# Graph network layer: edge-weighted aggregation, layer norm and segment-softmax attention

A Trainium2 kernel in raw Bass, and a series of changes to it. Each change is traced through the code, then its result is given.

The first loop gathers one value per edge, builds one-hot matrices on DVE and lets PE sum 512-edge chunks into `psA`, which DVE adds to `acc`; a layer norm then leaves `x1`. The second loop runs `NC` chunks: Pool gathers rows of `x1_dram` into eight `XS` slots, PE transposes them into `psX`, ACT copies them to `XT`, and PE forms scores in `psS` or `psS1`. DVE keeps a running negated maximum, ACT takes the exponentials into `Pm`, and one trip later PE transposes them into `psT`, DVE copies that to `PT`, and `weigh` multiplies it with `XS` into `psV`. A further-visit loop handles chunks that span several windows. Counting semaphores, some seeded with 1, order the engines, and in the second loop `vv` is the chunk number counted from 1.

## The inputs

The reference program's inputs, by name, type and shape:

~~~text
x: float32 [6250, 64]
src: int32 [200000]
dst: int32 [200000]
edge_attr3_2x64: float32 [200000, 2, 64]
L1_gnn_Wq: float32 [4, 64, 64]
L1_gnn_Wk: float32 [4, 64, 64]
L1_gnn_Wv: float32 [4, 64, 64]
L1_gnn_Wout: float32 [64, 64]
~~~

## The kernel

This version passes the check below.

~~~python
from contextlib import ExitStack
import numpy as np
import concourse.bass as bass
from concourse import mybir
ALU = mybir.AluOpType
ACT = mybir.ActivationFunctionType
F32 = mybir.dt.float32
I32 = mybir.dt.int32
AX_X = mybir.AxisListType.X
P = 128
CPP = 4
CH = P * CPP
BETA, GAMMA = 0.2, 0.95
MASKED = -1.0e30
NO_MAX = 1.0e25
FMAX = 3.4028234663852886e38
def gnn_resnorm_kernel(nc, x, src, dst, edge, Wq, Wk, Wv, Wout, out):
    N, D = x.shape
    E = src.shape[0]
    H = Wq.shape[0]
    NB = -(-N // P)
    NPAD = NB * P
    GN = P // H // 2
    NG = NPAD // GN
    NW = NG // 2
    WPB = P // (2 * GN)
    HP = P // 2
    D2 = 2 * D
    EW = D2 + 1
    FULL = E // CH
    TAIL = (E - FULL * CH) // CPP
    S1 = 6
    S2 = 8
    SB = 4
    NC = -(-(FULL + 1) // S2) * S2
    EPAD = NC * CH
    TP_ = NC // CPP
    assert FULL % S1 == 0 and TAIL > 0 and (E - FULL * CH) % CPP == 0 and NC % CPP == 0
    UG = -(-NB // 4)
    LAST = N - (NB - 1) * P
    ctx = ExitStack()
    with ctx:
        def sb(name, shape, dt=F32):
            return ctx.enter_context(nc.sbuf_tensor(name, shape, dt))
        def pb(name):
            return ctx.enter_context(nc.psum_tensor(name, [P, 512], F32))
        def sem(name):
            return ctx.enter_context(nc.semaphore(name))
        src_pad = nc.dram_tensor("src_pad", [EPAD], I32, kind="Internal").ap()
        dst_pad = nc.dram_tensor("dst_pad", [EPAD], I32, kind="Internal").ap()
        zmax_dram = nc.dram_tensor("zmax_dram", [NPAD, 1], F32, kind="Internal").ap()
        x1_dram = nc.dram_tensor("x1_dram", [NPAD, D], F32, kind="Internal").ap()
        visits_dram = nc.dram_tensor("visits_dram", [3, NC], I32, kind="Internal").ap()
        big = sb("big", [P, (NW + 1) * P])
        node_ids = big[:, 0:NPAD]
        acc = big[:, NPAD:NPAD + NB * EW]
        t0 = NPAD + NB * EW
        dst_all = big[0:TP_, t0:t0 + CPP * CH]
        dst_low = big[0:TP_, t0 + CPP * CH:t0 + 2 * CPP * CH]
        U = big[0:D, :]
        t1 = t0 + 2 * CPP * CH
        tmp = big[:, t1:t1 + NB * D]
        t2 = t1 + NB * D
        e_sb = [big[:, t2 + k * CPP * EW:t2 + (k + 1) * CPP * EW].rearrange("p (c e) -> p c e", c=CPP) for k in range(S1)]
        t3 = t2 + S1 * CPP * EW
        dst_raw = big[0:TP_, t3:t3 + CPP * CH].bitcast(I32)
        assert t3 + CPP * CH <= NW * P
        x1 = sb("x1", [P, NB * D])
        x1v = x1[:, :].rearrange("p (b d) -> p b d", d=D)
        tmpv = tmp[:, :].rearrange("p (b d) -> p b d", d=D)
        stat = sb("stat", [P, 4 * NB])
        ident = sb("ident", [P, P])
        lohi = sb("lohi", [TP_, 4 * CPP])
        lohi_i = sb("lohi_i", [TP_, 12 * CPP], I32)
        visits = sb("visits", [1, 3 * NC], I32)
        pads = sb("pads", [1, 2 * (EPAD - E)], I32)
        wv = sb("wv", [D, H, D])
        wo = sb("wo", [D, D])
        A = sb("A", [D, H, D])
        dst_i = [sb(f"dst_i{k}", [P, CPP], I32) for k in range(S1)]
        dst_f = [sb(f"dst_f{k}", [P, CPP]) for k in range(S1)]
        idx1 = [sb(f"idx1_{k}", [P, CPP], I32) for k in range(S1)]
        zm = [sb(f"zm{k}", [P, CPP]) for k in range(S1)]
        hot = [sb(f"hot{k}", [P, 2, P]) for k in range(2)]
        O = sb("O", [P, (NW + 1) * D])
        l_st = sb("l_st", [P, NW + 1])
        nm_st = sb("nm_st", [P, NW + 1])
        XS = sb("XS", [P, S2 * CPP * D])
        idx2 = [sb(f"idx2_{k}", [P, CPP], I32) for k in range(S2)]
        dst_b = [sb(f"dst_b{k}", [96, CH], I32) for k in range(SB)]
        XT = [sb(f"XT{k}", [96, CH]) for k in range(2)]
        wq, wk, wqT, wkT = (XT[k][0:D, a:a + H * D].rearrange("f (h d) -> f h d", h=H) for k in range(2) for a in (0, H * D))
        Ubuf = [sb(f"Ubuf{k}", [96, P]) for k in range(3)]
        win_ids = sb("win_ids", [96, NG])
        row_j = sb("row_j", [96, 2])
        Pm = sb("Pm", [P, CH])
        PT = sb("PT", [P, CH])
        PmX = sb("PmX", [P, CH])
        PTX = PmX
        curX = sb("curX", [P, 1])
        nm_oldX = sb("nm_oldX", [P, 1])
        rmaxX = sb("rmaxX", [P, 1])
        alphaX = sb("alphaX", [P, 1])
        rsumX = sb("rsumX", [P, 1])
        rmax = sb("rmax", [P, 1])
        cur = sb("cur", [P, 1])
        nm_old = sb("nm_old", [P, 1])
        alpha = sb("alpha", [P, 2])
        rsum = sb("rsum", [P, 2])
        OT = PT[0:D, :]
        aggT = Pm[0:D, 0:P]
        eqm = Pm[0:D, P:2 * P].bitcast(mybir.dt.uint32)
        psA, psS, psS1, psT, psV, psX, psM, psN = (
            pb(n) for n in ("psA", "psS", "psS1", "psT", "psV", "psX", "psM", "psN"))
        psSc = (psS, psS1)
        s_pads, s_padc, s_x, s_w, s_dall, s_zT, s_zc, s_zd, s_vst, s_vld = (
            sem(n) for n in ("pads_set", "pads_copied", "x_loaded", "w_loaded", "dst_all_loaded", "zT_done",
                             "zT_copied", "zmax_stored", "visits_stored", "visits_loaded"))
        s_const, s_init, dch, s_act = (sem(n) for n in ("constants", "initialised", "vector_chain", "act_stage"))
        ld1 = [sem(f"edges_loaded{k}") for k in range(S1)]
        lx1 = [sem(f"idx1_loaded{k}") for k in range(S1)]
        zg = [sem(f"zmax_gathered{k}") for k in range(S1)]
        head1, q_done, hot_a, hot_b, used_a, used_b, added = (
            sem(n) for n in ("head1", "q_done", "hot_a", "hot_b", "used_a", "used_b", "added"))
        s_wT, s_wTc, s_A, s_Ac = (sem(n) for n in ("wT", "wT_copied", "A_done", "A_copied"))
        s_x1, s_x1d, s_xT, s_xTc, s_up, s_uc = (
            sem(n) for n in ("x1_ready", "x1_stored", "xT_done", "xT_copied", "U_done", "U_copied"))
        gather_steps, turn_steps = sem("gather_steps"), sem("turn_steps")
        ld2 = [sem(f"dst2_loaded{k}") for k in range(SB)]
        lx2 = [sem(f"idx2_loaded{k}") for k in range(S2)]
        xg = [sem(f"x1_gathered{k}") for k in range(S2)]
        (head2, tx_done, xt_done, s_done, mask_done, u_done, tp_done, pt_done, pv_done, upd, max_done, dst_conv,
         cur_done, exp_done, al_done, nm_kept, nm_taken) = (
            sem(n) for n in ("head2", "tx_done", "xt_done", "s_done", "mask_done", "u_done", "tp_done", "pt_done",
                             "pv_done", "upd", "max_done", "dst_converted", "cur_done", "exp_done", "al_done", "nm_kept", "nm_taken"))
        (x_mask, x_u, x_s, x_max, x_nm, x_cur, x_kept, x_exp, x_tp, x_pt, x_pv, x_upd) = (
            sem(n) for n in ("x_mask", "x_u", "x_s", "x_max", "x_nm", "x_cur", "x_kept", "x_exp", "x_tp", "x_pt",
                             "x_pv", "x_upd"))
        s_on, s_ot, s_otc, s_ag, s_agc, s_y, s_yc, s_fin, s_out = (
            sem(n) for n in ("O_scaled", "OT_done", "OT_copied", "agg_done", "agg_copied", "y_done", "y_added",
                             "fin_ready", "out_stored"))
        edge_v = edge[0:FULL * CH].rearrange("(s p c) a d -> s p c (a d)", p=P, c=CPP)
        tail_v = edge[FULL * CH:E].rearrange("(p c) a d -> p c (a d)", c=CPP)
        src_v = src_pad.rearrange("(s p c) -> s p c", p=P, c=CPP)
        dst_v = dst_pad.rearrange("(s p c) -> s p c", p=P, c=CPP)
        dst_rows = dst_pad.rearrange("(s e) -> s e", e=CH)
        def xs(slot, c):
            return XS[:, (slot * CPP + c) * D:(slot * CPP + c + 1) * D]
        OTs = tmp[0:D, :]
        block = ctx.enter_context(nc.Block())
        @block.sync
        def _(sp):
            RW = 16
            sp.dma_start(src_pad[0:E].rearrange("(a b) -> a b", a=RW), src.rearrange("(a b) -> a b", a=RW)).then_inc(s_padc, 16)
            sp.dma_start(dst_pad[0:E].rearrange("(a b) -> a b", a=RW), dst.rearrange("(a b) -> a b", a=RW)).then_inc(s_padc, 16)
            sp.wait_ge(s_x, 16)
            sp.dma_start(x1v[:, 0:NB - 1, :], x[0:(NB - 1) * P, :].rearrange("(b p) d -> p b d", p=P)).then_inc(s_x, 16)
            sp.dma_start(x1v[0:LAST, NB - 1, :], x[(NB - 1) * P:N, :]).then_inc(s_x, 16)
            sp.wait_ge(s_pads, 2)
            sp.dma_start(dst_pad[E:EPAD].rearrange("(a b) -> a b", a=1), pads[0:1, 0:EPAD - E]).then_inc(s_padc, 16)
            sp.dma_start(src_pad[E:EPAD].rearrange("(a b) -> a b", a=1), pads[0:1, EPAD - E:]).then_inc(s_padc, 16)
            for t, w in ((wq, Wq), (wk, Wk), (wv, Wv)):
                sp.dma_start(t[:, :, :], w.rearrange("h f d -> f h d")).then_inc(s_w, 16)
            sp.dma_start(wo[:, :], Wout).then_inc(s_w, 16)
            sp.wait_ge(s_padc, 64)
            sp.dma_start(dst_raw[:, :], dst_pad.rearrange("(p n) -> p n", p=TP_)).then_inc(s_dall, 16)
            sp.wait_ge(s_zc, 1)
            sp.dma_start(zmax_dram.rearrange("(b p) o -> b (p o)", p=P), PT[0:NB, 0:P]).then_inc(s_zd, 16)
            sp.wait_ge(s_vst, 1)
            for r in range(3):
                sp.dma_start(visits_dram[r].rearrange("(p k) -> p k", k=CPP),
                             lohi_i[:, (9 + r) * CPP:(10 + r) * CPP]).then_inc(s_vst, 16)
            sp.wait_ge(s_vst, 49)
            sp.dma_start(visits[0:1, :], visits_dram.rearrange("r n -> (r n)").rearrange("(a n) -> a n", a=1)).then_inc(s_vld, 16)
            def load1(c, k):
                sp.wait_ge(head1, c + 3)
                if isinstance(c, int):
                    sp.dma_start(e_sb[k][0:TAIL, :, 0:D2], tail_v).then_inc(ld1[k], 16)
                    sp.dma_start(dst_i[k][:, :], dst_v[c]).then_inc(ld1[k], 16)
                    sp.dma_start(idx1[k][:, :], src_v[c]).then_inc(lx1[k], 16)
                else:
                    sp.dma_start(e_sb[k][:, :, 0:D2], edge_v[bass.ds(c, 1)].rearrange("s p c d -> (s p) c d")).then_inc(ld1[k], 16)
                    sp.dma_start(dst_i[k][:, :], dst_v[bass.ds(c, 1)].rearrange("s p c -> (s p) c")).then_inc(ld1[k], 16)
                    sp.dma_start(idx1[k][:, :], src_v[bass.ds(c, 1)].rearrange("s p c -> (s p) c")).then_inc(lx1[k], 16)
            with sp.Fori(0, FULL // S1) as i:
                for k in range(S1):
                    load1(i * S1 + k, k)
            load1(FULL, 0)
            sp.wait_ge(s_x1, 1)
            sp.dma_start(x1_dram.rearrange("(b p) d -> p b d", p=P), x1v[:, :, :]).then_inc(s_x1d, 16)
            with sp.Fori(0, NC // S2) as i:
                for k in range(S2):
                    c = i * S2 + k
                    sp.wait_ge(head2, c + 3)
                    sp.dma_start(idx2[k][:, :], src_v[bass.ds(c, 1)].rearrange("s p c -> (s p) c")).then_inc(lx2[k], 16)
                    sp.wait_ge(head2, c + (3 + S2 - SB))
                    sp.dma_start(dst_b[k % SB][D:96, :], dst_rows[bass.ds(c, 1), :].broadcast_to([2 * GN, CH])).then_inc(ld2[k % SB], 16)
            sp.wait_ge(head2, NC + 3)
            sp.dma_start(dst_b[0][D:96, :], dst_rows[0:1, :].broadcast_to([2 * GN, CH])).then_inc(ld2[0], 16)
            sp.wait_ge(s_fin, 1)
            sp.dma_start(out[0:(NB - 1) * P, :].rearrange("(b p) d -> p b d", p=P), tmpv[:, 0:NB - 1, :]).then_inc(s_out, 16)
            sp.dma_start(out[(NB - 1) * P:N, :], tmpv[0:LAST, NB - 1, :]).then_inc(s_out, 16)
            sp.wait_ge(s_out, 32)
        @block.gpsimd
        def _(pool):
            pool.memset(pads[0:1, 0:EPAD - E], -1).then_inc(s_pads, 1)
            pool.memset(pads[0:1, EPAD - E:], 0).then_inc(s_pads, 1)
            pool.memset(ident[:, :], 1.0).then_inc(s_const, 1)
            pool.wait_ge(s_const, 1)
            pool.affine_select(out=ident[:, :], in_=ident[:, :], compare_op=ALU.is_equal, fill=0.0, base=0,
                               pattern=[[-1, P]], channel_multiplier=1).then_inc(s_const, 1)
            pool.wait_ge(s_const, 2)
            pool.iota(node_ids, [[1, NPAD]], base=0, channel_multiplier=0,
                      allow_small_or_imprecise_dtypes=True).then_inc(s_const, 1)
            pool.wait_ge(s_const, 3)
            pool.iota(win_ids[D:96, :], [[GN, NG]], base=0, channel_multiplier=0,
                      allow_small_or_imprecise_dtypes=True).then_inc(s_const, 1)
            pool.wait_ge(s_const, 4)
            pool.iota(row_j[D:96, :], [[0, 2]], base=0, channel_multiplier=1,
                      allow_small_or_imprecise_dtypes=True).then_inc(s_const, 1)
            pool.wait_ge(s_const, 5)
            for t in Ubuf:
                last = pool.memset(t[:, :], MASKED)
            last.then_inc(s_const, 1)
            pool.wait_ge(s_const, 6)
            for t in Ubuf:
                mask_w = t[D:96, :].rearrange("j (g h n) -> j g h n", g=2, h=H)
                last = pool.affine_select(out=mask_w, in_=mask_w, compare_op=ALU.is_equal, fill=0.0, base=0,
                                          pattern=[[-GN, 2], [0, H], [-1, GN]], channel_multiplier=1)
            last.then_inc(s_const, 1)
            pool.wait_ge(s_const, 7)
            def gather1(c, k, i):
                pool.wait_ge(head1, c + 3)
                pool.wait_ge(lx1[k], i * 16 + 16)
                pool.sem_inc(gather_steps, 1)
                for j in range(CPP):
                    pool.indirect_dma_start(zm[k][:, j:j + 1], None, zmax_dram,
                                            bass.IndirectOffsetOnAxis(ap=idx1[k][:, j:j + 1], axis=0)).then_inc(zg[k], 16)
            pool.wait_ge(s_zd, 16)
            with pool.Fori(0, FULL // S1) as i:
                for k in range(S1):
                    gather1(i * S1 + k, k, i)
            gather1(FULL, 0, FULL // S1)
            pool.wait_ge(s_x1d, 16)
            with pool.Fori(0, NC // S2) as i:
                for k in range(S2):
                    pool.wait_ge(head2, i * S2 + (k + 3))
                    pool.wait_ge(lx2[k], i * 16 + 16)
                    pool.sem_inc(gather_steps, 1)
                    for j in range(CPP):
                        pool.indirect_dma_start(xs(k, j), None, x1_dram,
                                                bass.IndirectOffsetOnAxis(ap=idx2[k][:, j:j + 1], axis=0)).then_inc(xg[k], 16)
            pool.wait_ge(head2, NC + 3)
            for j in range(CPP):
                pool.indirect_dma_start(xs(0, j), None, x1_dram,
                                        bass.IndirectOffsetOnAxis(ap=idx2[0][:, j:j + 1], axis=0)).then_inc(xg[0], 16)
        @block.vector
        def _(dve):
            links = [0]
            def link(ins):
                links[0] += 1
                ins.then_inc(dch, 1)
                dve.wait_ge(dch, links[0])
            link(dve.memset(x1v[:, NB - 1, :], 0.0))
            dve.sem_inc(s_x, 16)
            dve.memset(acc, 0.0)
            for k in range(S1):
                dve.memset(e_sb[k][:, :, :], 1.0)
            dve.memset(psA[:, :], 0.0)
            dve.memset(O[:, :], 0.0)
            dve.memset(l_st[:, :], 0.0)
            dve.memset(nm_st[:, :], NO_MAX)
            dve.memset(Pm[:, :], 0.0)
            dve.memset(XS[:, (S2 - 1) * CPP * D:], 0.0)
            dve.memset(cur[:, :], NO_MAX)
            dve.memset(rsum[:, :], 0.0)
            dve.memset(U[:, NW * P:(NW + 1) * P], 0.0)
            link(dve.memset(alpha[:, :], 1.0))
            for s in (used_a, used_b, added, nm_kept, pt_done, pv_done, upd, exp_done, al_done, x_upd):
                dve.sem_inc(s, 1)
            dve.sem_inc(head1, S1)
            dve.sem_inc(head2, S2)
            dve.wait_ge(s_x, 48)
            link(dve.tensor_reduce(stat[:, 0:NB], x1v[:, :, :], AX_X, ALU.max))
            link(dve.tensor_scalar(stat[:, NB:2 * NB], stat[:, 0:NB], GAMMA, None, ALU.mult))
            dve.sem_inc(s_zT, 1)
            dve.wait_ge(s_zT, 2)
            dve.tensor_copy(PT[0:NB, 0:P], psM[0:NB, 0:P]).then_inc(s_zc, 1)
            dve.wait_ge(s_dall, 16)
            link(dve.tensor_copy(dst_all, dst_raw[:, :]))
            link(dve.tensor_scalar(dst_low, dst_all, 0.0, float(NPAD), ALU.is_lt, ALU.mult))
            link(dve.tensor_tensor(dst_low, dst_low, dst_all, ALU.add))
            c4 = CPP
            link(dve.tensor_reduce(lohi[:, 0:c4], dst_all.rearrange("p (k e) -> p k e", e=CH), AX_X, ALU.max))
            link(dve.tensor_reduce(lohi[:, c4:2 * c4], dst_low.rearrange("p (k e) -> p k e", e=CH), AX_X, ALU.min))
            link(dve.tensor_scalar(lohi[:, 2 * c4:3 * c4], lohi[:, 0:c4], 0.0, None, ALU.max))
            link(dve.tensor_tensor(lohi[:, 3 * c4:4 * c4], lohi[:, c4:2 * c4], lohi[:, 2 * c4:3 * c4], ALU.min))
            link(dve.tensor_copy(lohi_i[:, 0:2 * c4], lohi[:, 2 * c4:4 * c4]))
            def col(k):
                return lohi_i[:, k * c4:(k + 1) * c4]
            link(dve.tensor_scalar(lohi_i[:, 2 * c4:4 * c4], lohi_i[:, 0:2 * c4], GN.bit_length() - 1, None, ALU.logical_shift_right))
            link(dve.tensor_scalar(lohi_i[:, 4 * c4:6 * c4], lohi_i[:, 0:2 * c4], P.bit_length() - 1, None, ALU.logical_shift_right))
            link(dve.tensor_tensor(col(6), col(2), col(3), ALU.subtract))
            link(dve.tensor_scalar(col(7), col(6), 1, None, ALU.logical_shift_right))
            link(dve.tensor_scalar(col(11), col(7), 1.0, None, ALU.add))
            link(dve.tensor_scalar(col(6), col(3), 1, None, ALU.logical_shift_right))
            link(dve.tensor_tensor(col(7), col(3), col(6), ALU.subtract))
            link(dve.scalar_tensor_tensor(out=col(8), in0=col(6), scalar=256.0, in1=col(7), op0=ALU.mult, op1=ALU.add))
            link(dve.scalar_tensor_tensor(out=col(10), in0=col(11), scalar=65536.0, in1=col(8), op0=ALU.mult, op1=ALU.add))
            link(dve.tensor_tensor(col(6), col(4), col(5), ALU.subtract))
            link(dve.tensor_scalar(col(7), col(5), 256.0, 1.0, ALU.mult, ALU.add))
            link(dve.tensor_tensor(col(9), col(6), col(7), ALU.add))
            dve.sem_inc(s_vst, 1)
            dve.wait_ge(s_vld, 16)
            dve.wait_ge(s_const, 7)
            even = win_ids[D:96, :].rearrange("j (w g) -> j w g", g=2)[:, :, 0]
            odd = win_ids[D:96, :].rearrange("j (w g) -> j w g", g=2)[:, :, 1]
            link(dve.tensor_scalar(row_j[D:96, 1:2], row_j[D:96, 0:1], float(GN), -2.0 * GN, ALU.is_ge, ALU.mult))
            link(dve.scalar_tensor_tensor(out=row_j[D:96, 1:2], in0=row_j[D:96, 1:2], scalar=float(GN),
                                          in1=row_j[D:96, 0:1], op0=ALU.add, op1=ALU.add))
            link(dve.tensor_scalar(even, even, row_j[D:96, 0:1], None, ALU.add))
            link(dve.tensor_scalar(odd, odd, row_j[D:96, 1:2], None, ALU.add))
            v = dve.alloc_register("visit")
            w = dve.alloc_register("window")
            wp = dve.alloc_register("window_before")
            hi = dve.alloc_register("windows")
            dve.reg_mov(v, 1)
            dve.reg_mov(wp, 0)
            def add_before(wpv, vv):
                dve.wait_ge(used_b, vv)
                dve.wait_ge(added, vv)
                o = acc[:, bass.ds(wpv * EW, EW)]
                dve.tensor_tensor(o, o, psA[:, 0:EW], ALU.add).then_inc(added, 1)
            def chunk1(c, k, i):
                code = dve.value_load(visits[0:1, bass.ds(c, 1)], min_val=1, max_val=256 * NW)
                dve.sem_inc(head1, 1)
                dve.wait_ge(ld1[k], i * 32 + 32)
                dve.tensor_copy(dst_f[k][:, :], dst_i[k][:, :]).then_inc(dst_conv, 1)
                dve.wait_ge(zg[k], i * (16 * CPP) + 16 * CPP)
                for j in range(CPP):
                    last = dve.scalar_tensor_tensor(out=e_sb[k][:, j, 0:D], in0=e_sb[k][:, j, D:D2],
                                                    scalar=zm[k][:, j:j + 1], in1=e_sb[k][:, j, 0:D],
                                                    op0=ALU.mult, op1=ALU.add)
                last.then_inc(q_done, 1)
                dve.wait_ge(dst_conv, c + 1)
                dve.reg_alu(w, code, 8, ALU.logical_shift_right)
                dve.reg_alu(hi, code, 255, ALU.bitwise_and)
                with dve.Fori(0, dve.snap(hi, min_val=1, max_val=NB)):
                    wv = dve.snap(w, min_val=0, max_val=NB - 1)
                    wpv = dve.snap(wp, min_val=0, max_val=NB - 1)
                    vv = dve.snap(v, min_val=1)
                    ids = node_ids[:, bass.ds(wv * P, P)].unsqueeze(1).broadcast_to([P, 2, P])
                    for half, (free, made) in enumerate(((used_a, hot_a), (used_b, hot_b))):
                        dve.wait_ge(free, vv)
                        dve.tensor_tensor(hot[half][:, :, :], ids,
                                          dst_f[k][:, 2 * half:2 * half + 2].unsqueeze(2).broadcast_to([P, 2, P]),
                                          ALU.is_equal).then_inc(made, 1)
                    add_before(wpv, vv)
                    dve.reg_mov(wp, w)
                    dve.reg_add(w, w, 1)
                    dve.reg_add(v, v, 1)
            with dve.Fori(0, FULL // S1) as i:
                for k in range(S1):
                    chunk1(i * S1 + k, k, i)
            chunk1(FULL, 0, FULL // S1)
            add_before(dve.snap(wp, min_val=0, max_val=NB - 1), dve.snap(v, min_val=1))
            dve.wait_ge(added, dve.snap(v, min_val=1) + 1)
            accv = acc.rearrange("p (b e) -> p b e", e=EW)
            sum_q, sum_e, deg = accv[:, :, 0:D], accv[:, :, D:D2], accv[:, :, D2:EW]
            link(dve.tensor_scalar(sum_e, sum_e, 1e-6, None, ALU.add))
            link(dve.reciprocal(tmpv[:, :, :], sum_e))
            link(dve.tensor_tensor(tmpv[:, :, :], tmpv[:, :, :], sum_q, ALU.mult))
            link(dve.tensor_scalar(deg, deg, 0.5, None, ALU.is_gt))
            link(dve.tensor_scalar(tmp[:, :], tmp[:, :], 1.0 - BETA, None, ALU.mult))
            link(dve.scalar_tensor_tensor(out=tmp[:, :], in0=x1[:, :], scalar=BETA - 1.0, in1=tmp[:, :],
                                          op0=ALU.mult, op1=ALU.add))
            link(dve.tensor_tensor(tmpv[:, :, :], tmpv[:, :, :], deg.broadcast_to([P, NB, D]), ALU.mult))
            link(dve.scalar_tensor_tensor(out=x1[:, :], in0=x1[:, :], scalar=2.0, in1=tmp[:, :],
                                          op0=ALU.mult, op1=ALU.add))
            def layer_norm(o, n_act):
                s = stat[:, 0:NB]
                m = stat[:, NB:2 * NB]
                link(dve.tensor_reduce(s, x1v[:, :, :], AX_X, ALU.add))
                link(dve.tensor_scalar(m, s, 1.0 / D, None, ALU.mult))
                link(dve.tensor_tensor(x1v[:, :, :], x1v[:, :, :], m.unsqueeze(2).broadcast_to([P, NB, D]), ALU.subtract))
                link(dve.tensor_tensor(tmp[:, :], x1[:, :], x1[:, :], ALU.mult))
                link(dve.tensor_reduce(s, tmpv[:, :, :], AX_X, ALU.add))
                link(dve.tensor_scalar(m, s, 1.0 / D, 1e-5, ALU.mult, ALU.add))
                dve.sem_inc(s_act, 1)
                dve.wait_ge(s_act, n_act)
                link(dve.reciprocal(s, stat[:, 2 * NB:3 * NB]))
                return dve.tensor_tensor(o, x1v[:, :, :], s.unsqueeze(2).broadcast_to([P, NB, D]), ALU.mult)
            layer_norm(x1v[:, :, :], 2).then_inc(s_x1, 1)
            HALVES = (slice(0, HP), slice(HP, P))
            def table(c):
                return dve.value_load(visits[0:1, bass.ds(c + NC, 1)], min_val=65536, max_val=(NW + 1) * 65536)
            ra, rb = dve.alloc_register("first_group"), dve.alloc_register("scratch")
            def group_ids(code):
                dve.reg_alu(ra, code, 255, ALU.bitwise_and)
                dve.reg_alu(rb, code, 8, ALU.logical_shift_right)
                dve.reg_alu(rb, rb, 255, ALU.bitwise_and)
                dve.reg_add(ra, ra, rb)
                return win_ids[D:96, bass.ds(dve.snap(ra, min_val=0, max_val=NG - 1), 1)]
            def mask(k, ids, s):
                dve.tensor_scalar(XT[k % 2][D:96, :].rearrange("j (c p) -> j c p", c=CPP),
                                  dst_b[k % SB][D:96, :].rearrange("j (p c) -> j c p", c=CPP),
                                  ids, None, ALU.not_equal).then_inc(s, 1)
            def update(cols, al, rs, ps, done):
                for half, cw in zip(HALVES, cols):
                    ls = l_st[half, bass.ds(cw, 1)]
                    dve.scalar_tensor_tensor(out=ls, in0=ls, scalar=al[half], in1=rs[half], op0=ALU.mult, op1=ALU.add)
                for half, cw in zip(HALVES, cols):
                    o = O[half, bass.ds(cw * D, D)]
                    last = dve.scalar_tensor_tensor(out=o, in0=o, scalar=al[half], in1=ps[half, 0:D],
                                                    op0=ALU.mult, op1=ALU.add)
                last.then_inc(done, 1)
            cc = dve.alloc_register("chunk")
            code_r = dve.alloc_register("table")
            col_r = [[dve.alloc_register(f"column{g}{q}") for g in range(2)] for q in range(2)]
            xv = dve.alloc_register("further_visit")
            xa = dve.alloc_register("further_group")
            xc = [dve.alloc_register(f"further_column{g}") for g in range(2)]
            dve.reg_mov(cc, 1)
            dve.reg_mov(xv, 1)
            for r in (*col_r[0], *col_r[1]):
                dve.reg_mov(r, 0)
            dve.reg_mov(code_r, table(0))
            dve.wait_ge(ld2[0], 16)
            mask(0, group_ids(code_r), mask_done)
            def finish(vv):
                dve.wait_ge(tp_done, vv)
                dve.wait_ge(pv_done, vv)
                dve.tensor_copy(PT[:, :], psT[:, :]).then_inc(pt_done, 1)
            def finish_update(q, vv, cols):
                dve.wait_ge(pv_done, vv + 1)
                dve.wait_ge(al_done, vv)
                dve.wait_ge(upd, vv)
                update(cols, alpha[:, q:q + 1], rsum[:, q:q + 1], psV, upd)
            with dve.Fori(0, NC // S2) as i:
                for k in range(S2):
                    c = i * S2 + k
                    q = k % 2
                    vv = dve.snap(cc, min_val=1)
                    dve.reg_alu(col_r[q][0], code_r, 255, ALU.bitwise_and)
                    dve.reg_alu(hi, code_r, 16, ALU.logical_shift_right)
                    dve.reg_alu(col_r[q][1], code_r, 8, ALU.logical_shift_right)
                    dve.reg_alu(col_r[q][1], col_r[q][1], 255, ALU.bitwise_and)
                    now = tuple(dve.snap(r, min_val=0, max_val=NW) for r in col_r[q])
                    before = tuple(dve.snap(r, min_val=0, max_val=NW) for r in col_r[1 - q])
                    finish(vv)
                    dve.wait_ge(al_done, vv)
                    dve.wait_ge(nm_kept, vv)
                    dve.sem_inc(head2, 1)
                    for half, cw in zip(HALVES, now):
                        last = dve.tensor_copy(nm_old[half, :], nm_st[half, bass.ds(cw, 1)])
                    last.then_inc(nm_taken, 1)
                    nxt = table(c + 1) if k < S2 - 1 else dve.value_load(
                        visits[0:1, bass.ds(i * S2 + (k + 1 + NC), 1)], min_val=1, max_val=(NW + 1) * 65536)
                    dve.wait_ge(s_done, vv)
                    dve.tensor_reduce(rmax[:, :], psSc[q][:, :], AX_X, ALU.max).then_inc(max_done, 1)
                    dve.wait_ge(max_done, vv)
                    dve.wait_ge(nm_taken, vv)
                    dve.scalar_tensor_tensor(out=cur[:, :], in0=rmax[:, :], scalar=-1.0, in1=nm_old[:, :],
                                             op0=ALU.mult, op1=ALU.min).then_inc(cur_done, 1)
                    dve.reg_mov(code_r, nxt)
                    dve.wait_ge(ld2[(k + 1) % SB], i * (16 * S2 // SB) + 16 * ((k + 1) // SB + 1))
                    mask(k + 1, group_ids(code_r), mask_done)
                    for half, cw in zip(HALVES, now):
                        last = dve.scalar_tensor_tensor(out=nm_st[half, bass.ds(cw, 1)], in0=rmax[half, :], scalar=-1.0,
                                                        in1=nm_old[half, :], op0=ALU.mult, op1=ALU.min)
                    last.then_inc(nm_kept, 1)
                    finish_update(1 - q, vv, before)
                    dve.reg_add(cc, cc, 1)
                    with dve.If_ne(hi, 1):
                        dve.reg_add(xa, col_r[q][0], col_r[q][1])
                        with dve.Fori(1, dve.snap(hi, min_val=2, max_val=NW)):
                            dve.reg_add(xa, xa, 2)
                            dve.reg_alu(xc[1], xa, 1, ALU.logical_shift_right)
                            dve.reg_sub(xc[0], xa, xc[1])
                            xcols = tuple(dve.snap(r, min_val=0, max_val=NW) for r in xc)
                            xx = dve.snap(xv, min_val=1)
                            dve.wait_ge(x_upd, xx)
                            dve.wait_ge(nm_kept, vv + 1)
                            dve.wait_ge(upd, vv + 1)
                            dve.wait_ge(s_done, vv)
                            mask(k, win_ids[D:96, bass.ds(dve.snap(xa, min_val=0, max_val=NG - 1), 1)], x_mask)
                            for half, cw in zip(HALVES, xcols):
                                last = dve.tensor_copy(nm_oldX[half, :], nm_st[half, bass.ds(cw, 1)])
                            last.then_inc(x_nm, 1)
                            dve.wait_ge(x_s, xx)
                            dve.tensor_reduce(rmaxX[:, :], psM[:, :], AX_X, ALU.max).then_inc(x_max, 1)
                            dve.wait_ge(x_max, xx)
                            dve.wait_ge(x_nm, xx)
                            dve.scalar_tensor_tensor(out=curX[:, :], in0=rmaxX[:, :], scalar=-1.0, in1=nm_oldX[:, :],
                                                     op0=ALU.mult, op1=ALU.min).then_inc(x_cur, 1)
                            for half, cw in zip(HALVES, xcols):
                                last = dve.scalar_tensor_tensor(out=nm_st[half, bass.ds(cw, 1)], in0=rmaxX[half, :],
                                                                scalar=-1.0, in1=nm_oldX[half, :],
                                                                op0=ALU.mult, op1=ALU.min)
                            last.then_inc(x_kept, 1)
                            dve.wait_ge(x_tp, xx)
                            dve.tensor_copy(PTX[:, :], psN[:, :]).then_inc(x_pt, 1)
                            dve.wait_ge(x_pv, xx)
                            dve.wait_ge(x_exp, xx)
                            update(xcols, alphaX[:, :], rsumX[:, :], psA, x_upd)
                            dve.wait_ge(x_kept, xx)
                            dve.wait_ge(x_upd, xx + 1)
                            dve.reg_add(xv, xv, 1)
            vv = dve.snap(cc, min_val=1)
            last_q = (NC - 1) % 2
            finish(vv)
            finish_update(last_q, vv, tuple(dve.snap(r, min_val=0, max_val=NW) for r in col_r[last_q]))
            dve.wait_ge(upd, vv + 1)
            Ov = O[:, 0:NW * D].rearrange("p (w d) -> p w d", d=D)
            link(dve.tensor_scalar(l_st[:, :], l_st[:, :], 1e-30, None, ALU.max))
            link(dve.reciprocal(l_st[:, :], l_st[:, :]))
            link(dve.tensor_tensor(Ov, Ov, l_st[:, 0:NW].unsqueeze(2).broadcast_to([P, NW, D]), ALU.mult))
            dve.sem_inc(s_on, 1)
            for b in range(NB):
                dve.wait_ge(s_ag, b + 1)
                link(dve.tensor_scalar(OTs[:, 0:P], psM[0:D, 0:P], 1.0 / H, None, ALU.mult))
                link(dve.tensor_tensor(eqm[:, :], OTs[:, 0:P], OTs[:, 0:P], ALU.is_equal))
                if b > 0:
                    dve.wait_ge(s_y, b)
                link(dve.memset(aggT[:, :], 0.0))
                link(dve.copy_predicated(aggT[:, :], eqm[:, :], OTs[:, 0:P]))
                dve.tensor_scalar(aggT[:, :], aggT[:, :], -FMAX, FMAX, ALU.max, ALU.min).then_inc(s_agc, 1)
                dve.wait_ge(s_y, b + 1)
                last = dve.scalar_tensor_tensor(out=x1v[:, b, :], in0=x1v[:, b, :], scalar=2.0, in1=psN[:, 0:D],
                                                op0=ALU.mult, op1=ALU.add)
                last.then_inc(s_yc, 1)
            dve.wait_ge(s_yc, NB)
            layer_norm(tmpv[:, :, :], 4).then_inc(s_fin, 1)
        @block.scalar
        def _(act):
            act.wait_ge(s_wT, 1)
            act.copy(wqT[:, :, :].rearrange("d h f -> d (h f)"), psS[0:D, 0:H * D]).then_inc(s_wTc, 1)
            act.copy(wkT[:, :, :].rearrange("d h f -> d (h f)"), psT[0:D, 0:H * D]).then_inc(s_wTc, 1)
            act.wait_ge(s_A, 1)
            act.mul(A[:, :, :].rearrange("d h f -> d (h f)"), psX[0:D, 0:H * D], float(D) ** -0.5).then_inc(s_Ac, 1)
            act.wait_ge(s_act, 1)
            act.activation(stat[:, 2 * NB:3 * NB], stat[:, NB:2 * NB], ACT.Sqrt).then_inc(s_act, 1)
            for g in range(UG):
                nb = min(4, NB - 4 * g)
                act.wait_ge(s_xT, g + 1)
                if g > 0:
                    act.wait_ge(s_up, 2 * g)
                act.copy(XT[0][0:D, 0:nb * P], psX[0:D, 0:nb * P]).then_inc(s_xTc, 1)
                for hp in range(2):
                    act.wait_ge(s_up, 2 * g + hp + 1)
                    ps = (psS, psT)[hp]
                    for h in range(2):
                        dstu = U[:, 4 * g * WPB * P:(4 * g + nb) * WPB * P].rearrange("f (w h n) -> f w h n", h=H, n=GN)[:, :, 2 * hp + h, :]
                        last = act.copy(dstu, ps[h * D:(h + 1) * D, 0:nb * P].rearrange("f (w n) -> f w n", n=GN))
                    last.then_inc(s_uc, 1)
            cc = act.alloc_register("chunk")
            code_r = act.alloc_register("table")
            n = act.alloc_register("windows")
            xv = act.alloc_register("further_visit")
            xa = act.alloc_register("further_group")
            xc = [act.alloc_register(f"further_column{g}") for g in range(2)]
            def table(c):
                return act.value_load(visits[0:1, bass.ds(c + NC, 1)], min_val=1, max_val=(NW + 1) * 65536)
            def take_U(t, even, odd, s):
                act.copy(t[0:D, 0:HP], U[:, bass.ds(even * P, HP)])
                act.copy(t[0:D, HP:P], U[:, bass.ds(odd * P + HP, HP)]).then_inc(s, 1)
            def take_U_of(code, t):
                act.reg_alu(xc[0], code, 255, ALU.bitwise_and)
                act.reg_alu(xc[1], code, 8, ALU.logical_shift_right)
                act.reg_alu(xc[1], xc[1], 255, ALU.bitwise_and)
                take_U(t, *(act.snap(r, min_val=0, max_val=NW) for r in xc), u_done)
            act.reg_mov(cc, 1)
            act.reg_mov(xv, 1)
            act.wait_ge(s_uc, 2 * UG)
            act.reg_mov(code_r, table(0))
            take_U_of(code_r, Ubuf[0])
            act.wait_ge(tx_done, 1)
            act.copy(XT[0][0:D, :], psX[0:D, :]).then_inc(xt_done, 1)
            with act.Fori(0, NC // S2) as i:
                for k in range(S2):
                    q = k % 2
                    vv = act.snap(cc, min_val=1)
                    act.reg_alu(n, code_r, 16, ALU.logical_shift_right)
                    act.reg_alu(xa, code_r, 255, ALU.bitwise_and)
                    act.reg_alu(code_r, code_r, 8, ALU.logical_shift_right)
                    act.reg_alu(code_r, code_r, 255, ALU.bitwise_and)
                    act.reg_add(xa, xa, code_r)
                    act.reg_mov(code_r, table(i * S2 + (k + 1)))
                    take_U_of(code_r, Ubuf[1 - q])
                    act.wait_ge(tx_done, vv + 1)
                    act.copy(XT[1 - q][0:D, :], psX[0:D, :]).then_inc(xt_done, 1)
                    act.wait_ge(tp_done, vv)
                    act.wait_ge(cur_done, vv)
                    act.wait_ge(upd, vv)
                    act.activation(Pm[:, :], psSc[q][:, :], ACT.Exp, bias=cur[:, :],
                                   accum_out=rsum[:, q:q + 1]).then_inc(exp_done, 1)
                    act.activation(alpha[:, q:q + 1], nm_old[:, :], ACT.Exp,
                                   bias=cur[:, :], scale=-1.0).then_inc(al_done, 1)
                    act.reg_add(cc, cc, 1)
                    with act.If_ne(n, 1):
                        with act.Fori(1, act.snap(n, min_val=2, max_val=NW)):
                            act.reg_add(xa, xa, 2)
                            act.reg_alu(xc[1], xa, 1, ALU.logical_shift_right)
                            act.reg_sub(xc[0], xa, xc[1])
                            xx = act.snap(xv, min_val=1)
                            act.wait_ge(x_upd, xx)
                            take_U(Ubuf[2], *(act.snap(r, min_val=0, max_val=NW) for r in xc), x_u)
                            act.wait_ge(x_cur, xx)
                            act.activation(PmX[:, :], psM[:, :], ACT.Exp, bias=curX[:, :], accum_out=rsumX[:, :])
                            act.activation(alphaX[:, :], nm_oldX[:, :], ACT.Exp, bias=curX[:, :],
                                           scale=-1.0).then_inc(x_exp, 1)
                            act.reg_add(xv, xv, 1)
            act.wait_ge(s_on, 1)
            for b in range(NB):
                act.wait_ge(s_ot, b + 1)
                if b > 0:
                    act.wait_ge(s_ag, b)
                act.copy(OT[:, :], psS[0:D, :]).then_inc(s_otc, 1)
            act.wait_ge(s_act, 3)
            act.activation(stat[:, 2 * NB:3 * NB], stat[:, NB:2 * NB], ACT.Sqrt).then_inc(s_act, 1)
        @block.tensor
        def _(pe):
            pe.wait_ge(s_const, 2)
            pe.wait_ge(s_zT, 1)
            pe.transpose(psM[0:NB, 0:P], stat[:, NB:2 * NB], ident[:, :]).then_inc(s_zT, 1)
            pe.wait_ge(s_w, 64)
            for h in range(H):
                pe.transpose(psS[0:D, h * D:(h + 1) * D], wq[:, h, :], ident[0:D, 0:D])
                last = pe.transpose(psT[0:D, h * D:(h + 1) * D], wk[:, h, :], ident[0:D, 0:D])
            last.then_inc(s_wT, 1)
            pe.wait_ge(s_wTc, 2)
            for h in range(H):
                last = pe.matmul(psX[0:D, h * D:(h + 1) * D], wqT[:, h, :], wkT[:, h, :], start=True, stop=True)
            last.then_inc(s_A, 1)
            v = pe.alloc_register("visit")
            n = pe.alloc_register("windows")
            pe.reg_mov(v, 1)
            pe.wait_ge(s_vld, 16)
            def chunk1(c, k):
                code = pe.value_load(visits[0:1, bass.ds(c, 1)], min_val=1, max_val=256 * NW)
                pe.wait_ge(q_done, c + 1)
                pe.reg_alu(n, code, 255, ALU.bitwise_and)
                with pe.Fori(0, pe.snap(n, min_val=1, max_val=NB)):
                    vv = pe.snap(v, min_val=1)
                    pe.wait_ge(added, vv + 1)
                    for half, (made, used) in enumerate(((hot_a, used_a), (hot_b, used_b))):
                        pe.wait_ge(made, vv)
                        for j in range(2):
                            last = pe.matmul(psA[:, 0:EW], hot[half][:, j, :], e_sb[k][:, 2 * half + j, :],
                                             start=(half == 0 and j == 0), stop=(half == 1 and j == 1))
                        last.then_inc(used, 1)
                    pe.reg_add(v, v, 1)
            with pe.Fori(0, FULL // S1) as i:
                for k in range(S1):
                    chunk1(i * S1 + k, k)
            chunk1(FULL, 0)
            pe.wait_ge(s_x1, 1)
            pe.wait_ge(s_Ac, 1)
            for g in range(UG):
                nb = min(4, NB - 4 * g)
                if g > 0:
                    pe.wait_ge(s_xTc, g)
                for b in range(nb):
                    last = pe.transpose(psX[0:D, b * P:(b + 1) * P], x1v[:, 4 * g + b, :], ident[:, :])
                last.then_inc(s_xT, 1)
                pe.wait_ge(s_xTc, g + 1)
                for hp in range(2):
                    if g > 0:
                        pe.wait_ge(s_uc, 2 * g - 1 + hp)
                    pe.matmul((psS, psT)[hp][:, 0:nb * P], A[:, 2 * hp:2 * hp + 2, :].rearrange("f h d -> f (h d)"),
                              XT[0][0:D, 0:nb * P], start=True, stop=True).then_inc(s_up, 1)
            pe.wait_ge(s_uc, 2 * UG)
            cc = pe.alloc_register("chunk")
            xv = pe.alloc_register("further_visit")
            pe.reg_mov(cc, 1)
            pe.reg_mov(xv, 1)
            count_r = pe.alloc_register("windows_here")
            def turn_rows(k):
                for j in range(CPP):
                    last = pe.transpose(psX[0:D, j * P:(j + 1) * P], xs(k, j), ident[:, :])
                last.then_inc(tx_done, 1)
            def turn_probs(probs, ps, done):
                for j in range(CPP):
                    last = pe.transpose(ps[:, j * P:(j + 1) * P], probs[:, j * P:(j + 1) * P], ident[:, :])
                last.then_inc(done, 1)
            def weigh(k, pt, ps, done):
                for j in range(CPP):
                    last = pe.matmul(ps[:, 0:D], pt[:, j * P:(j + 1) * P], xs(k, j), start=(j == 0), stop=(j == CPP - 1))
                last.then_inc(done, 1)
            def finish(k, vv, ahead):
                pe.wait_ge(exp_done, vv)
                pe.wait_ge(pt_done, vv)
                turn_probs(Pm, psT, tp_done)
                if ahead is not None:
                    k2, count = ahead
                    pe.wait_ge(xg[k2], count)
                    pe.wait_ge(xt_done, vv)
                    pe.sem_inc(turn_steps, 1)
                    turn_rows(k2)
                pe.wait_ge(pt_done, vv + 1)
                pe.wait_ge(upd, vv)
                weigh(k, PT, psV, pv_done)
            pe.wait_ge(xg[0], 16 * CPP)
            turn_rows(0)
            with pe.Fori(0, NC // S2) as i:
                for k in range(S2):
                    q = k % 2
                    vv = pe.snap(cc, min_val=1)
                    pe.wait_ge(mask_done, vv)
                    pe.wait_ge(u_done, vv)
                    pe.wait_ge(xt_done, vv)
                    pe.matmul(psSc[q][:, :], Ubuf[q][:, :], XT[q][:, :], start=True, stop=True).then_inc(s_done, 1)
                    n = pe.value_load(visits[0:1, bass.ds(i * S2 + (k + 2 * NC), 1)], min_val=1, max_val=NW)
                    finish((k - 1) % S2, vv, ((k + 1) % S2, i * (16 * CPP) + (16 * CPP) * (2 if k == S2 - 1 else 1)))
                    pe.reg_add(cc, cc, 1)
                    pe.reg_mov(count_r, n)
                    with pe.If_ne(count_r, 1):
                        with pe.Fori(1, pe.snap(count_r, min_val=2, max_val=NW)):
                            xx = pe.snap(xv, min_val=1)
                            pe.wait_ge(x_mask, xx)
                            pe.wait_ge(x_u, xx)
                            pe.matmul(psM[:, :], Ubuf[2][:, :], XT[q][:, :], start=True, stop=True).then_inc(x_s, 1)
                            pe.wait_ge(x_exp, xx)
                            pe.sem_inc(turn_steps, 1)
                            turn_probs(PmX, psN, x_tp)
                            pe.wait_ge(x_pt, xx)
                            weigh(k, PTX, psA, x_pv)
                            pe.reg_add(xv, xv, 1)
            finish((NC - 1) % S2, pe.snap(cc, min_val=1), None)
            pe.wait_ge(s_on, 1)
            for b in range(NB):
                if b > 0:
                    pe.wait_ge(s_otc, b)
                for j in range(WPB):
                    last = pe.transpose(psS[0:D, j * P:(j + 1) * P], O[:, (b * WPB + j) * D:(b * WPB + j + 1) * D], ident[:, :])
                last.then_inc(s_ot, 1)
                pe.wait_ge(s_otc, b + 1)
                if b > 0:
                    pe.wait_ge(s_agc, b)
                otv = OT[:, :].rearrange("f (j h n) -> f h j n", j=2 * WPB, h=H)
                for h in range(H):
                    last = pe.matmul(psM[0:D, 0:P], wv[:, h, :], otv[:, h, :, :], start=(h == 0), stop=(h == H - 1))
                last.then_inc(s_ag, 1)
                pe.wait_ge(s_agc, b + 1)
                if b > 0:
                    pe.wait_ge(s_yc, b)
                pe.matmul(psN[:, 0:D], aggT[:, :], wo[:, :], start=True, stop=True).then_inc(s_y, 1)
_INS = ["x", "src", "dst", "edge_attr3_2x64", "L1_gnn_Wq", "L1_gnn_Wk", "L1_gnn_Wv", "L1_gnn_Wout"]
def kernel(**inputs):
    import concourse.bacc as bacc
    from concourse.bass_utils import run_bass_kernel_spmd
    nc = bacc.Bacc("TRN2", target_bir_lowering=False, num_devices=1)
    arrays, args = {}, []
    for name in _INS:
        a = np.ascontiguousarray(inputs[name])
        arrays[f"in_{name}"] = a
        args.append(nc.dram_tensor(f"in_{name}", a.shape, mybir.dt.from_np(a.dtype), kind="ExternalInput").ap())
    out = nc.dram_tensor("out", inputs["x"].shape, F32, kind="ExternalOutput").ap()
    gnn_resnorm_kernel(nc, *args, out)
    r = run_bass_kernel_spmd(nc, [arrays], core_ids=[0])
    return r.results[0]["out"]
~~~

## The check

Each version is built for the chip and then run in the instruction-level simulator with its race detector on. The run must end, and the outputs must be finite and agree with the reference within bounds. A version can fail by a data race (a PSUM bank conflict among them), a semaphore race, a deadlock, NaN or inf, wrong values, a read of memory that it has not written, or a refusal by the build. The simulator fills memory that was never written with NaN and refuses most reads of bytes that still belong to an earlier tile.

## Change 1, to the kernel above

~~~diff
--- before.py
+++ after.py
@@ -427,7 +427,7 @@
             dve.reg_mov(code_r, table(0))
             dve.wait_ge(ld2[0], 16)
             mask(0, group_ids(code_r), mask_done)
-            def finish(vv):
+            def finish(q, vv):
                 dve.wait_ge(tp_done, vv)
                 dve.wait_ge(pv_done, vv)
                 dve.tensor_copy(PT[:, :], psT[:, :]).then_inc(pt_done, 1)
@@ -447,7 +447,6 @@
                     dve.reg_alu(col_r[q][1], col_r[q][1], 255, ALU.bitwise_and)
                     now = tuple(dve.snap(r, min_val=0, max_val=NW) for r in col_r[q])
                     before = tuple(dve.snap(r, min_val=0, max_val=NW) for r in col_r[1 - q])
-                    finish(vv)
                     dve.wait_ge(al_done, vv)
                     dve.wait_ge(nm_kept, vv)
                     dve.sem_inc(head2, 1)
@@ -469,6 +468,7 @@
                         last = dve.scalar_tensor_tensor(out=nm_st[half, bass.ds(cw, 1)], in0=rmax[half, :], scalar=-1.0,
                                                         in1=nm_old[half, :], op0=ALU.mult, op1=ALU.min)
                     last.then_inc(nm_kept, 1)
+                    finish(1 - q, vv)
                     finish_update(1 - q, vv, before)
                     dve.reg_add(cc, cc, 1)
                     with dve.If_ne(hi, 1):
@@ -508,7 +508,7 @@
                             dve.reg_add(xv, xv, 1)
             vv = dve.snap(cc, min_val=1)
             last_q = (NC - 1) % 2
-            finish(vv)
+            finish(last_q, vv)
             finish_update(last_q, vv, tuple(dve.snap(r, min_val=0, max_val=NW) for r in col_r[last_q]))
             dve.wait_ge(upd, vv + 1)
             Ov = O[:, 0:NW * D].rearrange("p (w d) -> p w d", d=D)
@@ -596,6 +596,8 @@
                                    accum_out=rsum[:, q:q + 1]).then_inc(exp_done, 1)
                     act.activation(alpha[:, q:q + 1], nm_old[:, :], ACT.Exp,
                                    bias=cur[:, :], scale=-1.0).then_inc(al_done, 1)
+                    act.wait_ge(tx_done, vv + 1)
+                    act.copy(XT[1 - q][0:D, :], psX[0:D, :]).then_inc(xt_done, 1)
                     act.reg_add(cc, cc, 1)
                     with act.If_ne(n, 1):
                         with act.Fori(1, act.snap(n, min_val=2, max_val=NW)):
~~~

The change moves the DVE `finish` call from the top of each chunk to after the `nm_kept` increment, giving it an unused argument, and adds on ACT, after the `alpha` activation, another wait on `tx_done` and copy of `psX` into `XT[1 - q]`. Two things are to be checked: whether each `xt_done` count matches the chunk PE waits for, and whether every wait around the moved `finish` can be met.

One copy before the loop brings `xt_done` to 1. Each trip keeps the copy above `act.wait_ge(tp_done, vv)` and gains one below the `alpha` activation, so trip n ends at 2n + 1, while PE's `pe.wait_ge(xt_done, vv)` expects n + 1 for its next chunk. In trip 1, with `q` 0, both copies write `XT[1][0:D, :]`. Between them ACT waits on `tp_done`, `cur_done`, `upd` and `tx_done`. Those lead back to PE work that waited for `xt_done` 1 only, the copy into `XT[0]`. No wait covers the first write of `XT1` before the second, and queue order is issue order, so the two writes race.

The moved `finish` needs `tp_done` and `pv_done` at `vv`. `turn_probs` gives the first from `exp_done` and `pt_done` of the trip before; the second is the previous `weigh`. Its `pt_done` `vv + 1` releases `weigh`, which `finish_update` awaits. All can be met.

The surplus count also lets PE in trip 2 rewrite `psX` under the second copy, a fault on a chip too. That conflict needs the second copy, which already races inside its own trip.

Verdict: it fails with a data race.

Result: the version failed with a data race.

~~~text
RaceCondition: Single-core race (core 0)
WRITE(XT1) without proper synchronization with prior op WRITE(XT1) which is Activation instruction #75, but this WRITE is only synchronized with Activation instructions through #72.
Prior Instruction I-3698 : ACT TensorCopy wait:S[tx_done]>=R[Activation_tmp_3695] out=[dt.float32@XT1_set:[[512, 64], [1, 512]]] in=[dt.float32@psX_set:[[512, 64], [1, 512]]]  update:S[xt_done]++1
Current Instruction I-3705 : ACT TensorCopy wait:S[tx_done]>=R[Activation_tmp_3695] out=[dt.float32@XT1_set:[[512, 64], [1, 512]]] in=[dt.float32@psX_set:[[512, 64], [1, 512]]]  update:S[xt_done]++1
~~~

## Change 2, to the kernel above

~~~diff
--- before.py
+++ after.py
@@ -427,7 +427,7 @@
             dve.reg_mov(code_r, table(0))
             dve.wait_ge(ld2[0], 16)
             mask(0, group_ids(code_r), mask_done)
-            def finish(vv):
+            def finish(q, vv):
                 dve.wait_ge(tp_done, vv)
                 dve.wait_ge(pv_done, vv)
                 dve.tensor_copy(PT[:, :], psT[:, :]).then_inc(pt_done, 1)
@@ -447,7 +447,6 @@
                     dve.reg_alu(col_r[q][1], col_r[q][1], 255, ALU.bitwise_and)
                     now = tuple(dve.snap(r, min_val=0, max_val=NW) for r in col_r[q])
                     before = tuple(dve.snap(r, min_val=0, max_val=NW) for r in col_r[1 - q])
-                    finish(vv)
                     dve.wait_ge(al_done, vv)
                     dve.wait_ge(nm_kept, vv)
                     dve.sem_inc(head2, 1)
@@ -469,6 +468,7 @@
                         last = dve.scalar_tensor_tensor(out=nm_st[half, bass.ds(cw, 1)], in0=rmax[half, :], scalar=-1.0,
                                                         in1=nm_old[half, :], op0=ALU.mult, op1=ALU.min)
                     last.then_inc(nm_kept, 1)
+                    finish(1 - q, vv)
                     finish_update(1 - q, vv, before)
                     dve.reg_add(cc, cc, 1)
                     with dve.If_ne(hi, 1):
@@ -508,7 +508,7 @@
                             dve.reg_add(xv, xv, 1)
             vv = dve.snap(cc, min_val=1)
             last_q = (NC - 1) % 2
-            finish(vv)
+            finish(last_q, vv)
             finish_update(last_q, vv, tuple(dve.snap(r, min_val=0, max_val=NW) for r in col_r[last_q]))
             dve.wait_ge(upd, vv + 1)
             Ov = O[:, 0:NW * D].rearrange("p (w d) -> p w d", d=D)
@@ -587,8 +587,6 @@
                     act.reg_add(xa, xa, code_r)
                     act.reg_mov(code_r, table(i * S2 + (k + 1)))
                     take_U_of(code_r, Ubuf[1 - q])
-                    act.wait_ge(tx_done, vv + 1)
-                    act.copy(XT[1 - q][0:D, :], psX[0:D, :]).then_inc(xt_done, 1)
                     act.wait_ge(tp_done, vv)
                     act.wait_ge(cur_done, vv)
                     act.wait_ge(upd, vv)
@@ -596,6 +594,8 @@
                                    accum_out=rsum[:, q:q + 1]).then_inc(exp_done, 1)
                     act.activation(alpha[:, q:q + 1], nm_old[:, :], ACT.Exp,
                                    bias=cur[:, :], scale=-1.0).then_inc(al_done, 1)
+                    act.wait_ge(tx_done, vv + 1)
+                    act.copy(XT[1 - q][0:D, :], psX[0:D, :]).then_inc(xt_done, 1)
                     act.reg_add(cc, cc, 1)
                     with act.If_ne(n, 1):
                         with act.Fori(1, act.snap(n, min_val=2, max_val=NW)):
~~~

The change moves the DVE `finish` call to after the `nm_kept` increment and moves ACT's copy of `psX` into `XT[1 - q]` from before the `Pm` activation to after the `alpha` activation. Two things are to be checked: whether the waits among PE, ACT and DVE stay free of a cycle, and whether `XT[1 - q]` is overwritten only after every score matmul reading it has finished.

In trip `vv` PE's score matmul needs `mask_done`, `u_done` and `xt_done` at `vv`, all supplied by the trip before or the prelude. `turn_probs` needs `exp_done` and `pt_done` at `vv`: a seed of 1 plus `vv - 1` trips. `turn_rows` needs `xt_done` `vv`. DVE reaches `cur_done` from `s_done` `vv`, then `finish` takes `tp_done` `vv` and gives `pt_done` `vv + 1`; `weigh` follows, then `finish_update`. ACT needs `tp_done`, `cur_done`, `upd` at `vv` and `tx_done` `vv + 1`, none of which needs this trip's `exp_done` or `xt_done`. The waits run one way and no cycle closes.

`XT[1 - q]` was last read by chunk `vv - 1`, including its further visits. PE issues those matmuls before score matmul `vv`, and the Trainium skill's TensorE page states that matmuls complete in program order. ACT's copy follows `act.wait_ge(cur_done, vv)`, and `cur` follows `max_done` and `s_done` at `vv`, so those reads are over. One copy per trip gives `xt_done` `vv + 1`, which gates both the next score matmul and the next write of `psX`.

Verdict: it passes the check.

Result: the version passed the check.

## Change 3, on top of change 2

~~~diff
--- before.py
+++ after.py
@@ -130,9 +130,9 @@
         lx2 = [sem(f"idx2_loaded{k}") for k in range(S2)]
         xg = [sem(f"x1_gathered{k}") for k in range(S2)]
         (head2, tx_done, xt_done, s_done, mask_done, u_done, tp_done, pt_done, pv_done, upd, max_done, dst_conv,
-         cur_done, exp_done, al_done, nm_kept, nm_taken) = (
+         cur_done, exp_done, al_done, nm_kept, nm_taken, pt_half) = (
             sem(n) for n in ("head2", "tx_done", "xt_done", "s_done", "mask_done", "u_done", "tp_done", "pt_done",
-                             "pv_done", "upd", "max_done", "dst_converted", "cur_done", "exp_done", "al_done", "nm_kept", "nm_taken"))
+                             "pv_done", "upd", "max_done", "dst_converted", "cur_done", "exp_done", "al_done", "nm_kept", "nm_taken", "pt_half"))
         (x_mask, x_u, x_s, x_max, x_nm, x_cur, x_kept, x_exp, x_tp, x_pt, x_pv, x_upd) = (
             sem(n) for n in ("x_mask", "x_u", "x_s", "x_max", "x_nm", "x_cur", "x_kept", "x_exp", "x_tp", "x_pt",
                              "x_pv", "x_upd"))
@@ -271,12 +271,11 @@
             dve.memset(l_st[:, :], 0.0)
             dve.memset(nm_st[:, :], NO_MAX)
             dve.memset(Pm[:, :], 0.0)
-            dve.memset(XS[:, (S2 - 1) * CPP * D:], 0.0)
             dve.memset(cur[:, :], NO_MAX)
             dve.memset(rsum[:, :], 0.0)
             dve.memset(U[:, NW * P:(NW + 1) * P], 0.0)
             link(dve.memset(alpha[:, :], 1.0))
-            for s in (used_a, used_b, added, nm_kept, pt_done, pv_done, upd, exp_done, al_done, x_upd):
+            for s in (used_a, used_b, added, nm_kept, pt_done, pt_half, pv_done, upd, exp_done, al_done, x_upd):
                 dve.sem_inc(s, 1)
             dve.sem_inc(head1, S1)
             dve.sem_inc(head2, S2)
@@ -430,7 +429,7 @@
             def finish(q, vv):
                 dve.wait_ge(tp_done, vv)
                 dve.wait_ge(pv_done, vv)
-                dve.tensor_copy(PT[:, :], psT[:, :]).then_inc(pt_done, 1)
+                dve.tensor_copy(PT[:, 0:CH // 2], psT[:, 0:CH // 2]).then_inc(pt_done, 1)
             def finish_update(q, vv, cols):
                 dve.wait_ge(pv_done, vv + 1)
                 dve.wait_ge(al_done, vv)
@@ -440,6 +439,7 @@
                 for k in range(S2):
                     c = i * S2 + k
                     q = k % 2
+                    dve.sem_inc(head2, 1)
                     vv = dve.snap(cc, min_val=1)
                     dve.reg_alu(col_r[q][0], code_r, 255, ALU.bitwise_and)
                     dve.reg_alu(hi, code_r, 16, ALU.logical_shift_right)
@@ -449,7 +449,6 @@
                     before = tuple(dve.snap(r, min_val=0, max_val=NW) for r in col_r[1 - q])
                     dve.wait_ge(al_done, vv)
                     dve.wait_ge(nm_kept, vv)
-                    dve.sem_inc(head2, 1)
                     for half, cw in zip(HALVES, now):
                         last = dve.tensor_copy(nm_old[half, :], nm_st[half, bass.ds(cw, 1)])
                     last.then_inc(nm_taken, 1)
@@ -464,9 +463,9 @@
                     dve.reg_mov(code_r, nxt)
                     dve.wait_ge(ld2[(k + 1) % SB], i * (16 * S2 // SB) + 16 * ((k + 1) // SB + 1))
                     mask(k + 1, group_ids(code_r), mask_done)
+                    dve.wait_ge(cur_done, vv)
                     for half, cw in zip(HALVES, now):
-                        last = dve.scalar_tensor_tensor(out=nm_st[half, bass.ds(cw, 1)], in0=rmax[half, :], scalar=-1.0,
-                                                        in1=nm_old[half, :], op0=ALU.mult, op1=ALU.min)
+                        last = dve.tensor_copy(nm_st[half, bass.ds(cw, 1)], cur[half, :])
                     last.then_inc(nm_kept, 1)
                     finish(1 - q, vv)
                     finish_update(1 - q, vv, before)
@@ -493,10 +492,9 @@
                             dve.wait_ge(x_nm, xx)
                             dve.scalar_tensor_tensor(out=curX[:, :], in0=rmaxX[:, :], scalar=-1.0, in1=nm_oldX[:, :],
                                                      op0=ALU.mult, op1=ALU.min).then_inc(x_cur, 1)
+                            dve.wait_ge(x_cur, xx)
                             for half, cw in zip(HALVES, xcols):
-                                last = dve.scalar_tensor_tensor(out=nm_st[half, bass.ds(cw, 1)], in0=rmaxX[half, :],
-                                                                scalar=-1.0, in1=nm_oldX[half, :],
-                                                                op0=ALU.mult, op1=ALU.min)
+                                last = dve.tensor_copy(nm_st[half, bass.ds(cw, 1)], curX[half, :])
                             last.then_inc(x_kept, 1)
                             dve.wait_ge(x_tp, xx)
                             dve.tensor_copy(PTX[:, :], psN[:, :]).then_inc(x_pt, 1)
@@ -588,6 +586,9 @@
                     act.reg_mov(code_r, table(i * S2 + (k + 1)))
                     take_U_of(code_r, Ubuf[1 - q])
                     act.wait_ge(tp_done, vv)
+                    act.wait_ge(pt_half, vv)
+                    act.wait_ge(pv_done, vv)
+                    act.copy(PT[:, CH // 2:CH], psT[:, CH // 2:CH]).then_inc(pt_half, 1)
                     act.wait_ge(cur_done, vv)
                     act.wait_ge(upd, vv)
                     act.activation(Pm[:, :], psSc[q][:, :], ACT.Exp, bias=cur[:, :],
@@ -610,6 +611,11 @@
                             act.activation(alphaX[:, :], nm_oldX[:, :], ACT.Exp, bias=curX[:, :],
                                            scale=-1.0).then_inc(x_exp, 1)
                             act.reg_add(xv, xv, 1)
+            vv = act.snap(cc, min_val=1)
+            act.wait_ge(tp_done, vv)
+            act.wait_ge(pt_half, vv)
+            act.wait_ge(pv_done, vv)
+            act.copy(PT[:, CH // 2:CH], psT[:, CH // 2:CH]).then_inc(pt_half, 1)
             act.wait_ge(s_on, 1)
             for b in range(NB):
                 act.wait_ge(s_ot, b + 1)
@@ -690,6 +696,7 @@
             def finish(k, vv, ahead):
                 pe.wait_ge(exp_done, vv)
                 pe.wait_ge(pt_done, vv)
+                pe.wait_ge(pt_half, vv)
                 turn_probs(Pm, psT, tp_done)
                 if ahead is not None:
                     k2, count = ahead
@@ -698,6 +705,7 @@
                     pe.sem_inc(turn_steps, 1)
                     turn_rows(k2)
                 pe.wait_ge(pt_done, vv + 1)
+                pe.wait_ge(pt_half, vv + 1)
                 pe.wait_ge(upd, vv)
                 weigh(k, PT, psV, pv_done)
             pe.wait_ge(xg[0], 16 * CPP)
~~~

The change splits the `psT` to `PT` copy between DVE and ACT with a new semaphore `pt_half`, drops the `XS` memset, signals `head2` earlier, and fills `nm_st` by copying `cur` and `curX`. Two things are to be checked: whether `pt_half` and `pt_done` order both halves against `turn_probs` and `weigh`, and whether every `XS` slot is written before `weigh` first reads it.

`pt_half` and `pt_done` are each seeded with 1 and gain one per trip. `turn_probs` waits for both at `vv` and `weigh` for both at `vv + 1`, so PE is ordered against both halves. Between the two readers stands nothing: DVE's copy waits for `tp_done` and `pv_done`, ACT's for those and `pt_half`, its own count. In trip 1 DVE's other waits lead back to `xt_done` 1, before ACT's loop. `psT` is `[P, 512]` in F32, 2048 bytes per partition, one bank, and both copies span 128 partitions. The Trainium skill's PSUM page states that two engines on one bank and quadrant collide, reads against reads and disjoint columns included. The first trip's two reads of `psT` are such a pair.

`weigh` in trip 1 reads slot (0 - 1) % 8 = 7. Its gather waits for `head2` 10; the seed is 8, so it needs trip 2's increment, behind `pv_done` 2 from that same `weigh`. Without the memset the slot is unwritten, a second fault. `weigh` waits for `pt_done` and `pt_half` 2, so both `psT` reads come first.

Verdict: it fails with a data race.

Result: the version failed with a data race.

~~~text
PsumBankConflict: PSUM bank conflict (core 0): DVE READ(psT) and the earlier Activation READ(psT) both use PSUM bank 3, partitions 0-31, and nothing orders them: the earlier instruction is Activation instruction #75 and engine DVE is only synchronized with Activation instructions through #72. Two engines may not access one 2048-byte PSUM bank within the same 32-partition quadrant at the same time, reads included and whether or not their bytes overlap (here partitions 0-127 on Activation and 0-127 on DVE): the bank is one single-ported RAM per partition and the hardware does not arbitrate. On trn2 the NEFF runs to completion and NRT reports TRAINIUM_NC_ERROR_TYPE_PSUM_COLLISION (NRT_EXEC_COMPLETED_WITH_ERR, code 1004), a colliding read can return corrupted data and a colliding Activation or DVE write is mostly dropped; measured for every pairing of a PE write, an Activation read or write and a DVE read or write in one block, clean across quadrants and across banks. Order the two with a semaphore wait, or put them on different banks. (neuron-cc's scheduler fences such pairs, in a pass concourse does not run; Tile serializes the accesses to each PSUM bank.)
[cut]
~~~

## Change 4, to the kernel above

~~~diff
--- before.py
+++ after.py
@@ -493,10 +493,9 @@
                             dve.wait_ge(x_nm, xx)
                             dve.scalar_tensor_tensor(out=curX[:, :], in0=rmaxX[:, :], scalar=-1.0, in1=nm_oldX[:, :],
                                                      op0=ALU.mult, op1=ALU.min).then_inc(x_cur, 1)
+                            dve.wait_ge(x_cur, xx)
                             for half, cw in zip(HALVES, xcols):
-                                last = dve.scalar_tensor_tensor(out=nm_st[half, bass.ds(cw, 1)], in0=rmaxX[half, :],
-                                                                scalar=-1.0, in1=nm_oldX[half, :],
-                                                                op0=ALU.mult, op1=ALU.min)
+                                last = dve.tensor_copy(nm_st[half, bass.ds(cw, 1)], curX[half, :])
                             last.then_inc(x_kept, 1)
                             dve.wait_ge(x_tp, xx)
                             dve.tensor_copy(PTX[:, :], psN[:, :]).then_inc(x_pt, 1)
~~~

The change makes the further-visit loop wait on `x_cur` and fill both halves of `nm_st` by copying `curX`, instead of recomputing the minimum from `rmaxX` and `nm_oldX`. Two things are to be checked: whether `x_cur` reaching `xx` means this visit's `curX` has been written, and whether `curX` keeps that value until both copies into `nm_st` have read it.

`x_cur` is absent from the list of seeded semaphores and only the `curX` instruction increments it, once per further visit. `xv` starts at 1 and rises by 1 per visit, so `x_cur` at `xx` needs all `xx` increments, the last on completion of this visit's `curX`. That instruction stands ahead of the new wait on the same queue and depends only on `x_max` and `x_nm`, so the wait can be met. ACT's wait on `x_cur` consumes nothing.

`curX` has its own `[P, 1]` tensor and one writer, the same instruction in the next visit. The second copy into `nm_st` increments `x_kept`, and near its end the body has `dve.wait_ge(x_kept, xx)`. The first copy precedes it in DVE's strict FIFO queue. The next write also stands behind `x_exp` `xx`, which covers ACT's two reads of `curX`. Both copies therefore see this visit's value.

That value is `rmaxX` times -1.0, then the minimum with `nm_oldX`: the expression removed. Each half copies partitions 0 to 63 or 64 to 127 onto themselves, so `nm_st` receives the same numbers.

Verdict: it passes the check.

Result: the version passed the check.

## Change 5, on top of change 2

~~~diff
--- before.py
+++ after.py
@@ -271,7 +271,6 @@
             dve.memset(l_st[:, :], 0.0)
             dve.memset(nm_st[:, :], NO_MAX)
             dve.memset(Pm[:, :], 0.0)
-            dve.memset(XS[:, (S2 - 1) * CPP * D:], 0.0)
             dve.memset(cur[:, :], NO_MAX)
             dve.memset(rsum[:, :], 0.0)
             dve.memset(U[:, NW * P:(NW + 1) * P], 0.0)
~~~

The change removes the DVE memset that zeroes the last slot of `XS`, slot `S2 - 1`, before the chunk loops start. Two things are to be checked: whether the first gather into that slot is ordered by `head2` against PE's accesses to it, and whether the slot holds finite, written data when the first `weigh` reads it through `xs`.

Pool's first gather into slot 7 waits for `head2` at 0 * 8 + (7 + 3) = 10. DVE seeds `head2` with `S2`, 8, and adds one per trip, so the value 10 comes in trip 2. Before that DVE runs `finish_update` of trip 1, which waits for `pv_done` 2; the seed is 1, so the second count is PE's first `weigh`. PE's `turn_rows` on slot 7 waits for `xg[7]` at 64. The gather is properly ordered, and it always follows the first `weigh`.

In trip 1 PE calls `finish((k - 1) % S2, ...)` with `k` 0, so `weigh` uses slot 7. Its waits are `exp_done` 1, `pt_done` 1 and 2, `upd` 1, and `xg[1]` and `xt_done` 1 for the rows ahead; none concerns `xg[7]`. The matmuls read `xs(7, j)` for four values of `j`, columns of `XS` whose only earlier writer was the removed memset.

`Pm` is zeroed, so `PT` holds zeros in this trip, but the matmul still reads its other operand. `weigh` thus reads a part of `XS` that nothing has written.

Verdict: it reads memory that it has not written, or goes out of bounds.

Result: the version read memory that it had not written, or went out of bounds.

~~~text
RuntimeError: Attempt to read data for sbuf tensor XS (id: 46) accessed memory that's uninitialized
~~~
